# A change to a kernel

A Trainium2 kernel in raw Bass. Each change is traced through the code before it is run; then its result is given, and at the end why.

## The inputs

From the reference program:

~~~python
kernel_name = 'mk_adj_ffn_d2_adj_r2_dc3b48'
~~~

The reference program's inputs, by name, type and shape:

~~~text
x: float32 [32, 256, 128]
adj: float32 [32, 256, 256]
L0_gnn_W_rel: float32 [128, 128]
L0_gnn_b_rel: float32 [128]
L0_gnn_W_root: float32 [128, 128]
L0_gnn_ln_gamma: float32 [128]
L0_gnn_ln_beta: float32 [128]
L0_ffn_Wr: float32 [128, 8]
L0_ffn_br: float32 [8]
L0_ffn_W1: float32 [8, 128, 256]
L0_ffn_b1: float32 [8, 256]
L0_ffn_W2: float32 [8, 256, 128]
L0_ffn_b2: float32 [8, 128]
L0_ffn_gamma: float32 [128]
L0_ffn_beta: float32 [128]
L1_gnn_W_t: float32 [128, 128]
L1_gnn_b_t: float32 [128]
L1_gnn_W_h: float32 [128, 128]
L1_gnn_theta: float32 [128, 128]
L1_ffn_router_w: float32 [8, 128]
L1_ffn_w1: float32 [8, 341, 128]
L1_ffn_w2: float32 [8, 128, 341]
L1_ffn_w3: float32 [8, 341, 128]
~~~

## The kernel

This version passes the check below. Parts that the changes do not touch are left out, as marked.

~~~python
import concourse.bass as bass
from concourse import mybir
from contextlib import ExitStack
P = 128
UNROLL = 4
PEEL = 12
LN_EPS = 1e-5
DEG_EPS = 1e-6
def pipeline(eng, count, lag, step, peel=PEEL, until=None, later=None, start=0):
    whole = count // UNROLL
    for n in range(start, peel):
        step(n, n % UNROLL)
    for first, end, do in ((peel, whole * UNROLL, step),) if until is None else ((peel, until, step), (until, whole * UNROLL, later)):
        with eng.Fori(first // UNROLL, end // UNROLL) as g:
            for u in range(UNROLL):
                do(g * UNROLL + u, u)
    for n in range(whole * UNROLL, count + lag):
        do(n, n % UNROLL)
def for_more(eng, first, end, step):
    with eng.Fori(first // UNROLL, end // UNROLL) as g:
        for u in range(UNROLL):
            step(g * UNROLL + u, u)
# ... lines 23 to 27 left out
def build(nc, x, adj, W_rel, b_rel, W_root, g_gamma, g_beta, Wr, br, W1, b1, W2, b2, f_gamma, f_beta,
# ... lines 29 to 32 left out
    AX = mybir.AxisListType
    B, S, D = x.shape
    T = S // P
    NT = B * T
    E, _, F = W1.shape
    FC = F // P
    K = 2
# ... lines 40 to 43 left out
    BLOCKS = 2
    NTB = NT // BLOCKS
    NGB = NTB * K + E
    NG = BLOCKS * NGB
# ... lines 48 to 51 left out
    with ctx:
# ... lines 53 to 56 left out
        def sem(name):
            return ctx.enter_context(nc.semaphore(name))
# ... lines 59 to 61 left out
        X = sb("X", [P, NT, D])
        HB = B // BLOCKS
# ... lines 64 to 69 left out
        hold = sb("hold", [1, 3])
# ... lines 71 to 81 left out
        ones = sb("ones", [P, P])
# ... lines 83 to 113 left out
        nbc = sb("nbc", [P, BLOCKS * NQ, 2, T])
        tri = sb("tri", [P, P])
        etab = sb("etab", [P, NG])
        etab_i = sb("etab_i", [1, NG + 8], mybir.dt.int32)
        etab_f = sb("etab_f", [1, NG + 8])
        gidx = sb("gidx", [P, NGB])
        tok_id = sb("tok_id", [P, NT])
        pad_row = sb("pad_row", [P, ROW])
        slots_dram = dram("slots_dram", (NG * P, ROW))
        y_dram = dram("y_dram", (K * NT * P, D))
        slot_i = sb("slot_i", [P, NT, K], mybir.dt.int32)
        scatter_i = sb("scatter_i", [P, NG], mybir.dt.int32)
        isk1 = sb("isk1", [P, 4, 1])
        gate = sb("gate", [P, NG])
        W1b = sb("W1b", [P, 4, K, F])
        W2b = sb("W2b", [P, 4, K, FC, D])
        gT = sb("gT", [P, 2, K, FC, S])
# ... lines 131 to 155 left out
        PS = pb("PS", [P, 8, 512])
        ps = [PS[:, i] for i in range(8)]
# ... lines 158 to 169 left out
        w13_raw += [w2flat[:, 2 * K * F:2 * K * F + W13]]
# ... lines 171 to 173 left out
        ajflat = AJ[:].rearrange("p a t s -> p (a t s)")
        dd, oo, mn, ee = [ajflat[:, i * 512:(i + 1) * 512].rearrange("p (a t c) -> p a t c", a=2, t=T) for i in range(4)]
        SR = NTB * E
# ... lines 177 to 182 stand in the diff
            def carve(*shape):
                n = 1
                for d in shape:
# ... lines 186 to 201 left out
        v_ = [in_xp(NTB) for _ in range(8)]
        cnt = [in_xp(E) for _ in range(6)]
# ... lines 204 to 206 left out
        z_y1, z_y2, z_sum = ya[:, 0, 0:2 * D], ybb[:, 0, 0:2 * D], ya[:, 1, 0:2 * D]
        def tokens(t, m):
            return t[:, bass.ds(m * T, T), :]
        def tile(t, m):
            return t[:, bass.ds(m, 1), :].rearrange("p o c -> p (o c)")
        s_id = sem("s_id"); s_ones = sem("s_ones"); s_row = sem("s_row"); s_wg = sem("s_wg"); s_colp = sem("s_colp"); s_col = sem("s_col"); s_cen = sem("s_cen"); s_mix = sem("s_mix"); s_wgp = sem("s_wgp"); s_wgm = sem("s_wgm")
        x_in = [sem(f"x_in{i}") for i in range(4)]
        adj_in = [sem(f"adj_in{i}") for i in range(4)]
        at_ps = sem("at_ps"); at_sb = sem("at_sb"); at_out = [sem(f"at_out{i}") for i in range(4)]
        stat = sem("stat"); pow0 = sem("pow0"); q_rdy = sem("q_rdy")
        ab_a = sem("ab_a"); nb1 = sem("nb1"); f_nb = sem("f_nb"); z_rdy = sem("z_rdy"); xx_rdy = sem("xx_rdy")
        z_ps = sem("z_ps"); hT_rdy = sem("hT_rdy"); hr_ps = sem("hr_ps"); hr_rdy = sem("hr_rdy")
        cv_ps = sem("cv_ps"); cv_read = sem("cv_read"); x1_rdy = sem("x1_rdy"); stat1 = sem("stat1"); q1_rdy = sem("q1_rdy"); pow1 = sem("pow1")
        xp_rdy = sem("xp_rdy"); xp_ps = sem("xp_ps"); xp_sb = sem("xp_sb")
        s_cst = sem("s_cst"); rlink = sem("rlink"); route0_ps = sem("route0_ps"); route0_in = sem("route0_in"); r_sub = sem("r_sub"); r_exp = sem("r_exp")
        r_b2 = sem("r_b2"); r_b2w = sem("r_b2w"); r_b2d = sem("r_b2d"); r_b2b = sem("r_b2b"); r_eidx = sem("r_eidx")
        w_in = [sem(f"w_in{i}") for i in range(4)]
        f_h = sem("f_h"); f_g = sem("f_g"); f_y = sem("f_y"); f_xn = sem("f_xn"); f_xb = sem("f_xb"); f_xbeta = sem("f_xbeta")
        f_sum = sem("f_sum"); f_st = sem("f_st"); f_q = sem("f_q"); f_pow = sem("f_pow"); f_n = sem("f_n"); f_gm = sem("f_gm"); x2_rdy = sem("x2_rdy")
        s_wc = sem("s_wc"); c_deg = sem("c_deg"); c_norm = sem("c_norm")
        ws_in = sem("ws_in")
        wp_ps = sem("wp_ps"); wp_sb = sem("wp_sb")
        at_in = [sem(f"at_in{i}") for i in range(4)]
        c_st = sem("c_st"); c_q = sem("c_q"); c_pow = sem("c_pow"); c_z = sem("c_z"); c_zt = sem("c_zt"); c_xT = sem("c_xT"); c_p = sem("c_p")
# ... lines 231 to 237 stand in the diff
        e_xt = sem("e_xt"); e_xT = sem("e_xT"); e_is = sem("e_is"); e_gate = sem("e_gate"); e_h = sem("e_h"); e_silu = sem("e_silu"); e_hh = sem("e_hh")
        e_ht = sem("e_ht"); e_hT = sem("e_hT"); e_y = sem("e_y"); e_ys = sem("e_ys"); e_sc = [sem(f"e_sc{i}") for i in range(4)]
        o_in = [sem(f"o_in{i}") for i in range(4)]; o_b = sem("o_b"); o_out = [sem(f"o_out{i}") for i in range(4)]
        z_in = sem("z_in"); z_b = sem("z_b"); z_out = sem("z_out")
# ... lines 242 to 251 left out
        LAG4 = M_LGC
        START2 = (0, 2 * HB + M_X3 - 1)
        START3 = (START2[0] + HB, START2[1] + HB)
# ... lines 255 to 260 stand in the diff
            return half * NQ + n - lag - half * HB
        def over_halves(ffn0, gnn1, t):
            for half in range(BLOCKS):
                n = t - START2[half] + half * HB
                if half * HB <= n < (half + 1) * HB + LAG3:
                    ffn0(n, half)
# ... lines 267 to 274 stand in the diff
            sp.dma_start(rows[0:1, :], g_gamma.rearrange("(a c) -> a c", a=1)).then_inc(s_row, 16)
            sp.dma_start(rows[1:2, :], g_beta.rearrange("(a c) -> a c", a=1)).then_inc(s_row, 16)
            sp.dma_start(rows[2:10, :], router_w).then_inc(s_row, 16)
            def load_raw(e):
                for i, w in enumerate((w1, w3)):
# ... lines 280 to 283 left out
            def load(n, u):
                if live(n, 0, B):
                    reused(sp, q_rdy, n, 4, per=3)
                    sp.dma_start(tokens(X, n), x[bass.ds(n, 1)].rearrange("o (p t) c -> p (o t) c", p=P)).then_inc(x_in[u], 16)
                m = n - L_ADJ
                if live(n, L_ADJ, B):
                    v = (u - L_ADJ) % 4
                    reused(sp, at_ps, m, 4)
                    sp.dma_start(AJ[:, v], adj[bass.ds(m, 1)].rearrange("o (p t) j -> p (o t) j", p=P)).then_inc(adj_in[v], 16)
                if isinstance(n, int) and n in range(4, 4 + 2 * E, 2):
                    load_raw(n // 2 - 2)
                m = n - L_STORE
                if live(n, L_STORE, B):
                    v = (u - L_STORE) % 4
                    sp.wait_ge(at_sb, m + 1)
                    sp.dma_start(adjT_dram[bass.ds(m, 1)].rearrange("o p f -> p (o f)"), AT[:, v].rearrange("p t i -> p (t i)")).then_inc(at_out[v], 16)
                if live(n, 0, B):
                    if isinstance(n, int) and n == 1:
                        sp.dma_start(Wr_sb[:], Wr).then_inc(s_cst, 16)
                        for i, w in enumerate((theta, W_h, W_t)):
# ... lines 304 to 310 left out
                    if isinstance(n, int) and n == 0:
# ... lines 312 to 314 left out
            pipeline(sp, B, L_STORE, load, peel=20)
            sp.wait_ge(r_eidx, 1)
            def load_b2(n):
                sp.dma_start(b2b[:, bass.ds(n, 4)].rearrange("p b c -> p (b c)"), b2w_dram[bass.ds(n, 4)].rearrange("b c -> (b c)").unsqueeze(0).to_broadcast([P, 4 * D])).then_inc(r_b2b, 16)
            def load_experts(n):
# ... lines 320 to 327 left out
                for k, e in enumerate((both % E, both // E)):
                    sp.dma_start(W1b[:, u, k], W1[bass.ds(e, 1)].rearrange("o d f -> d (o f)")).then_inc(w_in[u], 16)
                    sp.dma_start(W2b[:, u, k], W2[bass.ds(e, 1)].rearrange("o (c p) d -> p (o c) d", p=P)).then_inc(w_in[u], 16)
# ... lines 331 to 336 left out
            def load_pad(block, part):
                first = (block * NGB + part * (NGB // 4)) * P
                sp.dma_start(slots_dram[first:first + NGB // 4 * P].rearrange("(g p) c -> p g c", p=P),
                             pad_row[:].unsqueeze(1).to_broadcast([P, NGB // 4, ROW])).then_inc(d_pad[block], 16)
            sp.wait_ge(pad_out, 4)
            for half in range(BLOCKS):
                base = half * HB
                for n in range(base + 4 * half, base + HB):
# ... lines 345 to 352 left out
                for n in range(base + 4, base + HB):
                    load_adjT(n)
                    if half == 0 and n >= HB - 4:
                        load_experts(n + 4)
                if half == 0:
                    for n in range(HB, HB + 4):
                        load_adjT(n)
            sp.wait_ge(d_sc[0], 16 * K * NTB)
            def load_slots(n, u):
                reused(sp, e_gate, n, 4, per=2)
                reused(sp, e_xt, n, 4)
                sp.dma_start(XS[:, u], slots_dram[bass.ds(n * P, P)]).then_inc(e_in[u], 16)
            pipeline(sp, NGB, 0, load_slots, peel=4)
            sp.wait_ge(d_sc[1], 16 * K * NTB)
            for_more(sp, NGB, GIVEN, load_slots)
            for u in range(4):
                sp.wait_ge(e_sc[u], 16 * (NGB // 4))
# ... lines 370 to 386 stand in the diff
            sp.wait_ge(z_out, 16 * (NTB // 2))
            def load_y(n, u):
                if live(n, 0, NTB // 4):
                    if not isinstance(n, int) or n >= 4:
                        sp.wait_ge(o_out[u], (n - u) * 4)
                    sp.dma_start(ya[:, u].rearrange("p (b t c) -> p b t c", t=T, c=D), y_dram[bass.ds(n * 4 * P + NTB * P, 4 * P)].rearrange("(b p t) c -> p b t c", p=P, t=T)).then_inc(o_in[u], 16)
                    sp.dma_start(ybb[:, u].rearrange("p (b t c) -> p b t c", t=T, c=D), y_dram[bass.ds(n * 4 * P + (NTB + NT) * P, 4 * P)].rearrange("(b p t) c -> p b t c", p=P, t=T)).then_inc(o_in[u], 16)
            pipeline(sp, NTB // 4, 0, load_y, peel=4)
        @block.gpsimd
        def _(gp):
# ... lines 397 to 399 left out
            gp.memset(ones[:], 1.0).then_inc(s_ones, 1)
# ... lines 401 to 409 left out
            gp.iota(gidx[:], pattern=[[1, NGB]], base=0, channel_multiplier=0, allow_small_or_imprecise_dtypes=True).then_inc(pad_out, 1)
            gp.iota(tok_id[:].rearrange("p (b t) -> p b t", t=T), pattern=[[T * P, B], [1, T]], base=0, channel_multiplier=T, allow_small_or_imprecise_dtypes=True).then_inc(pad_out, 1)
            gp.affine_select(out=tri[:], in_=ones[:], compare_op=ALU.is_gt, fill=0.0, base=0,
# ... lines 413 to 417 left out
            def step(n, u):
                if live(n, 0, B):
# ... lines 420 to 423 left out
                    gp.tensor_tensor(ab[:, u, 0], q[:, u, 0], ones[:, 0:T], ALU.add)
                    gp.tensor_tensor(ab[:, u, 1], q[:, u, 0], nm[:, u], ALU.mult).then_inc(ab_a, 1)
                m = n - L_XX
                if live(n, L_XX, B):
# ... lines 428 to 430 left out
                    for t in range(T):
                        last = gp.tensor_scalar(xx[:, v, t], X[:, m * T + t], ab[:, v, 0, t:t + 1], ab[:, v, 1, t:t + 1], ALU.mult, ALU.add)
                    last.then_inc(xx_rdy, 1)
                m = n - L_X1
                if live(n, L_X1, B):
                    gp.wait_ge(q1_rdy, (m + 1) * 2)
                    gp.tensor_tensor(rstd1[:, bass.ds(m * T, T)], q1[:, (u - L_X1) % 2], minus_half[:, 0:T], ALU.pow).then_inc(pow1, 1)
                    gp.wait_ge(pow1, m + 1)
                    gp.tensor_tensor(bias1[:, bass.ds(m * T, T)], rstd1[:, bass.ds(m * T, T)], nm1[:, (u - L_X1) % 2], ALU.mult).then_inc(nb1, 1)
            for n in range(B + LAG1):
                step(n, n % UNROLL)
# ... lines 442 to 448 left out
            def ffn0(n, half):
# ... lines 450 to 455 left out
                if within(n, L_SUM, half):
                    v = m % 4
                    reused(gp, x2_rdy, m, 4)
                    gp.tensor_tensor(xbeta[:, v], tokens(X, m), fbet[:].unsqueeze(1).to_broadcast([P, T, D]), ALU.add).then_inc(f_xbeta, 1)
# ... lines 460 to 463 left out
            def dispatch(j, ks=range(K)):
                gp.wait_ge(q_done, 1 + j // NTB)
                for k in ks:
                    gp.indirect_dma_start(slots_dram, bass.IndirectOffsetOnAxis(ap=slot_i[:, j, k:k + 1].bitcast(mybir.dt.uint32), axis=0),
                                          rows_sb[:, j], None).then_inc(d_sc[j // NTB], 16)
            def gnn1(n, half):
                m = n - M_Z
                if within(n, M_Z, half) and half == 0:
# ... lines 472 to 474 left out
                    for t in range(T):
                        last = gp.tensor_scalar(z[:, m % 2, t], X[:, m * T + t], rstd[:, at, 0, t:t + 1], nbc[:, at, 0, t:t + 1], ALU.mult, ALU.add)
                    last.then_inc(c_z, 1)
                m = n - M_X3
                if within(n, M_X3, half) and half == 0:
                    gp.wait_ge(c_exp, m + 1)
                    gp.wait_ge(c_t2, m + 1)
                    gp.tensor_tensor(tokens(X, m), tokens(X, m), ee[:, m % 2], ALU.add).then_inc(x3_rdy, 1)
# ... lines 483 to 493 left out
            for t in range(TICKS):
                over_halves(ffn0, gnn1, t)
# ... lines 496 to 502 stand in the diff
                v = m % 4
                gp.wait_ge(e_ys, m + 1)
                if m >= 4:
                    gp.wait_ge(e_sc[v], m // 4 * 16)
# ... lines 507 to 514 stand in the diff
        @block.scalar
        def _(act):
            act.wait_ge(s_colp, 1)
# ... lines 518 to 525 left out
            def step(n, u):
                m = n - L_XPT
                if live(n, L_XPT, B):
                    act.wait_ge(xp_ps, m + 1)
                    act.activation(X0T[:, bass.ds(m * S, S)], ps_xp[:, 0:S], ACT.Identity, accum_out=tok_sum[:, bass.ds(m, 1)]).then_inc(xp_sb, 1)
                m = n - L_XP
                if live(n, L_XP, B):
# ... lines 533 to 535 left out
                    for t in range(T):
                        last = act.activation(xp[:, v % 2, t], tile(X, m * T + t), ACT.Identity, scale=rstd1[:, bass.ds(m * T + t, 1)], bias=bias1[:, bass.ds(m * T + t, 1)])
# ... lines 538 to 545 left out
                if live(n, L_AT, B):
# ... lines 547 to 549 left out
                    if not isinstance(m, int) or m >= 4:
# ... lines 551 to 558 left out
            def turned_out(e):
# ... lines 560 to 564 left out
                act.activation(w2T[0:HL, e, HC - 1], p2[0:HL, (HC - 1) * D:HC * D], ACT.Copy).then_inc(wp_sb, 1)
            pipeline(act, B, LAG1 - 2, step)
            for n in range(B + LAG1 - 2, B + LAG1):
                turned_out(n - (B + LAG1 - 2))
                step(n, n % UNROLL)
# ... lines 570 to 583 left out
            def ffn0(n, half):
# ... lines 585 to 591 left out
                if within(n, 0, half):
# ... lines 593 to 602 left out
                    for k in range(K):
                        act.wait_ge(f_h, n * K + k + 1)
                        for c in range(FC):
                            act.activation(gT[:, n % 2, k, c], ps[2 + n % 2 * K + k][:, c * S:(c + 1) * S], ACT.Gelu, bias=b1s[:, n, k, c:c + 1]).then_inc(f_g, 1)
            def route_exp(b):
                act.wait_ge(q_sub, b + 1)
                act.activation(R_of[b][1], R_of[b][0], ACT.Exp).then_inc(q_exp, 1)
# ... lines 610 to 658 left out
            def ffn1(n, u):
                m = n - N_MUL
                if live(n, N_MUL, NG):
                    v = (u - N_MUL) % 4
                    act.wait_ge(e_h, m + 1)
                    reused(act, e_hh, m, 2)
                    act.activation(sg[:, v % 2], ps[1 + v % 2][:, 0:H], ACT.Silu).then_inc(e_silu, 1)
                m = n - N_Y
                if live(n, N_Y, NG):
                    v = (u - N_Y) % 4
                    act.wait_ge(e_y, m + 1)
                    act.wait_ge(e_gate, (m + 1) * 2)
                    if not isinstance(m, int) or m >= RING:
                        act.wait_ge(e_sc[v], (m - v) * 4 + 16 - RING * 4)
                    act.activation(YS[:, m % RING] if isinstance(m, int) else YS[:, bass.ds(m % RING, 1)].rearrange("p o c -> p (o c)"), ps[6 + v % 2][:, 0:D], ACT.Copy, scale=gate[:, bass.ds(m, 1)]).then_inc(e_ys, 1)
                m = n - N_HT
                if live(n, N_HT, NG):
                    v = (u - N_HT) % 4
                    act.wait_ge(e_ht, m + 1)
                    reused(act, e_y, m, 2)
                    act.activation(hhT[:, v % 2].rearrange("p c s -> p (c s)"), ps[5][:, 0:HC * P], ACT.Copy).then_inc(e_hT, 1)
# ... lines 680 to 684 left out
            def store(n, u):
                act.wait_ge(o_b, n * 2 + 2)
                act.dma_start(out[bass.ds(n * 2 + B // BLOCKS, 2)].rearrange("b (p t) c -> p b t c", p=P), ya[:, u].rearrange("p (b t c) -> p b t c", t=T, c=D)).then_inc(o_out[u], 16)
            pipeline(act, NTB // 4, 0, store, peel=4)
            for u in range(4):
                act.wait_ge(o_out[u], 16 * (NTB // 16))
            act.wait_ge(z_out, 16 * (NTB // 2))
        @block.vector
        def _(dve):
# ... lines 694 to 701 left out
            def step(n, u):
# ... lines 703 to 706 left out
                if new:
                    held(x_in[u], (n - u) * 4 + 16)
                    for t in range(T):
                        dve.bn_stats(st[:, u % 2, t], tile(X, n * T + t)).then_inc(stat, 1)
                if old:
                    dve.wait_ge(xx_rdy, m + 1)
                    dve.wait_ge(cv_ps, m + 1)
                    dve.scalar_tensor_tensor(tokens(X, m), pc[:, :, 0:D], 0.0, xx[:, v], ALU.max, ALU.add).then_inc(x1_rdy, 1)
# ... lines 715 to 718 left out
                if old:
                    dve.wait_ge(x1_rdy, m + 1)
                    dve.tensor_scalar(deg[:, bass.ds(m * T, T)], pc[:, :, D:D + 1].rearrange("p t o -> p (t o)"), 1.0, None, ALU.mult).then_inc(cv_read, 1)
                    for t in range(T):
                        dve.bn_stats(st1[:, v % 2, t], tile(X, m * T + t)).then_inc(stat1, 1)
# ... lines 724 to 784 left out
            dve.tensor_copy(ohT[:], ps[3][0:E, 128:128 + K * B]).then_inc(route0_in, 1)
# ... lines 786 to 795 left out
            for c in range(FC):
                dve.tensor_copy(b1s[:, :, :, c:c + 1].rearrange("p b k o -> p k (b o)"), ps[7][:, 256 + c * K * B:256 + (c + 1) * K * B].rearrange("p (k b) -> p k b", k=K))
            dve.wait_ge(route0_ps, PS_DENSE)
            link(dve.tensor_copy(wk[:].rearrange("p b k -> p k b"), ps[3][:, 384:384 + K * B].rearrange("p (k b) -> p k b", k=K)))
            dve.tensor_copy(wd8[:], ps[3][0:E, 448:448 + B]).then_inc(route0_in, 1)
            dve.memset(hold[:], 0.0).then_inc(route0_in, 1)
            def ffn0(n, half):
# ... lines 803 to 805 left out
                py = ps[(1, 6)[m % 2]].rearrange("p (k t c) -> p k t c", k=K, t=T)
# ... lines 807 to 816 left out
                if old:
                    dve.wait_ge(f_gm, k + 1)
                    dve.wait_ge(f_xbeta, k + 1)
                    dve.tensor_tensor(tokens(X, k), yb[:, w], xbeta[:, w], ALU.add).then_inc(x2_rdy, 1)
# ... lines 821 to 831 left out
            def qlink_(ins):
                qlinks[0] += 1
                ins.then_inc(qlink, 1)
                dve.wait_ge(qlink, qlinks[0])
            def oe(v, n=NTB):
                return v.unsqueeze(2).to_broadcast([P, n, E])
            def ot(v, n=NTB):
                return v.unsqueeze(1).to_broadcast([P, n, E])
            def of_block(t, b):
                return t[:, b * NTB:(b + 1) * NTB]
            top = [v_[2], v_[3]]
            def route_logits(b):
                R = R_of[b]
                dve.wait_ge(c_lg, (b + 1) * HB)
                qlink_(dve.tensor_reduce(v_[0], lgt[b], AX.X, ALU.max))
# ... lines 847 to 915 stand in the diff
                qlink_(dve.tensor_scalar(etab_f[:, N_Y + b * NGB:N_Y + (b + 1) * NGB], etab_b[0:1], float(E), None, ALU.mult))
                now = etab_f[:, N_H + b * NGB:N_H + (b + 1) * NGB]
                qlink_(dve.tensor_tensor(now, now, etab_b[0:1], ALU.add))
                qlink_(dve.tensor_copy(etab_i[:, steps], etab_f[:, steps]))
                if b == 0:
                    qlink_(dve.memset(etab_i[:, 0:N_H], 0))
# ... lines 922 to 927 stand in the diff
                m = n - M_LGC
                if within(n, M_LGC, half):
                    at = m % HB * T
# ... lines 931 to 935 left out
                if within(n, M_X3, half) and half > 0:
                    dve.wait_ge(c_exp, j + 1)
                    dve.wait_ge(c_t2, j + 1)
                    dve.tensor_tensor(tokens(X, j), tokens(X, j), ee[:, j % 2], ALU.add).then_inc(x3_rdy, 1)
                if new:
                    dve.wait_ge(x2_rdy, n + 1)
                    for t in range(T):
                        dve.bn_stats(stc[:, at % 2, 0, t], X[:, n * T + t]).then_inc(c_st, 1)
# ... lines 944 to 953 left out
                if old:
                    held(x3_rdy, k + 1, 1)
                    for t in range(T):
                        dve.bn_stats(stc[:, at % 2, 1, t], X[:, k * T + t]).then_inc(c_st3, 1)
# ... lines 958 to 977 left out
                if mid:
# ... lines 979 to 981 left out
                    dve.scalar_tensor_tensor(tokens(X, m), oo[:, m % 2], 0.0, tokens(X, m), ALU.max, ALU.add).then_inc(c_t2, 1)
            for t in range(TICKS):
                over_halves(ffn0, gnn1, t)
                if t == ROUTING:
                    dve.wait_ge(pad_out, 6)
# ... lines 987 to 1012 stand in the diff
                    v = (u - N_MUL) % 4
                    dve.wait_ge(e_silu, m + 1)
                    reused(dve, e_ht, m, 2)
                    dve.tensor_tensor(hh[:, v % 2, 0:H], ps[3 + v % 2][:, 0:H], sg[:, v % 2], ALU.mult).then_inc(e_hh, 1)
                m = n - N_XT
                if live(n, N_XT, NG):
                    v = (u - N_XT) % 4
                    dve.wait_ge(e_xt, m + 1)
                    reused(dve, e_h, m, 2)
                    dve.tensor_copy(xsT[:, v % 2], ps[0][:, 0:P]).then_inc(e_xT, 1)
                    dve.tensor_scalar(isk1[:, v], XS[:, v, D + 2:D + 3], etab[:, bass.ds(m, 1)], None, ALU.is_equal).then_inc(e_is, 1)
                m = n - N_XT
                if live(n, N_XT, NG):
                    v = (u - N_XT) % 4
# ... lines 1027 to 1046 stand in the diff
                dve.wait_ge(o_in[u], (n - u) * 8 + 32)
                dve.tensor_tensor(ybb[:, u], ybb[:, u], ya[:, u], ALU.add).then_inc(o_b, 1)
                dve.wait_ge(o_b, n * 2 + 1)
                dve.tensor_tensor(ya[:, u], ybb[:, u], X[:, bass.ds(n * 4 + NTB, 4), :].rearrange("p t c -> p (t c)"), ALU.add).then_inc(o_b, 1)
            pipeline(dve, NTB // 4, 0, last_sum, peel=4)
        @block.tensor
        def _(pe):
# ... lines 1054 to 1107 left out
            def turn(e):
# ... lines 1109 to 1114 left out
                if e >= 2:
                    pe.wait_ge(wp_sb, e - 1)
# ... lines 1117 to 1124 left out
            pipeline(pe, B, LAG1 - 3, step)
            for n in range(B + LAG1 - 3, B + LAG1):
                turn(n - (B + LAG1 - 3)) if n < B + LAG1 - 1 else None
                step(n, n % UNROLL)
# ... lines 1129 to 1134 left out
            pe.matmul(ps[3][0:B, 0:E], ones[0:B, 0:B], rt[3][:], start=True, stop=True).then_inc(route0_ps, 1)
# ... lines 1136 to 1138 left out
            pe.matmul(ps[7][:, 64:64 + B], ones[0:B, :], each_e[:, 0], start=True, stop=False)
            pe.matmul(ps[7][:, 64:64 + B], times_E[:], each_e[:, 1], start=False, stop=True).then_inc(route0_ps, 1)
            for k in range(K):
# ... lines 1142 to 1145 left out
            for c in range(FC):
                last = pe.matmul(ps[7][:, 256 + c * K * B:256 + (c + 1) * K * B], b1_sb[:, c * P:(c + 1) * P], ohT[:], start=True, stop=True)
            last.then_inc(route0_ps, 1)
            pe.wait_ge(route0_in, IN_WEIGHT)
            pe.matmul(ps[3][:, 384:384 + K * B], ones[0:B, :], each_w[:].rearrange("p k b -> p (k b)"), start=True, stop=True)
# ... lines 1151 to 1155 left out
            pe.wait_ge(wp_sb, E)
# ... lines 1157 to 1164 left out
            def ffn0(n, half):
                if within(n, 0, half):
                    if n == HB:
                        pe.wait_ge(c_pr, HB)
                    pe.wait_ge(w_in[n % 4], n // 4 * 64 + 64)
                    reused(pe, f_g, n, 2, per=K * FC)
                    for k in range(K):
                        for c in range(FC):
                            last = pe.matmul(ps[2 + n % 2 * K + k][:, c * S:(c + 1) * S], W1b[:, n % 4, k, c * P:(c + 1) * P], X0T[:, n * S:(n + 1) * S], start=True, stop=True)
                        last.then_inc(f_h, 1)
                m = n - L_Y
                if within(n, L_Y, half):
                    if m == HB:
                        pe.wait_ge(c_o, HB * 3)
                    pe.wait_ge(f_g, (m + 1) * K * FC)
                    reused(pe, f_sum, m, 2, per=2)
                    for k in range(K):
                        for t in range(T):
                            at = (k * T + t) * D
                            for c in range(FC):
                                last = pe.matmul(ps[(1, 6)[m % 2]][:, at:at + D], gT[:, m % 2, k, c, t * P:(t + 1) * P], W2b[:, m % 4, k, c], start=(c == 0), stop=(c == FC - 1))
                    last.then_inc(f_y, 1)
# ... lines 1187 to 1194 stand in the diff
                    at = nth(n, M_ZT, half)
                    if at > 0:
                        pe.wait_ge(c_xT, at)
# ... lines 1198 to 1204 stand in the diff
                    if second:
                        m = n - M_Z3T
                        pe.wait_ge(c_z3, m + 1)
# ... lines 1208 to 1229 left out
                if within(n, M_P, half):
                    at = nth(n, M_P, half)
                    pp = PS[:, 2 + 2 * (m % 2):4 + 2 * (m % 2)]
                    if m % HB == 0:
                        pe.wait_ge(c_wc, 1)
                        pe.wait_ge(f_sum, (m + HB) * 2)
# ... lines 1236 to 1238 left out
                        last = pe.matmul(pp[:, t, 0:3 * D], turned[:, at % 2, t * P:(t + 1) * P], Wc[:].rearrange("p a c -> p (a c)"), start=True, stop=True)
                    last.then_inc(c_p, 1)
            for t in range(TICKS):
# ... lines 1242 to 1250 stand in the diff
                e_of_h, e_of_y = both % E, both // E
                m = n - N_Y
                if live(n, N_Y, NG):
                    v = (u - N_Y) % 4
                    pe.wait_ge(e_hT, m + 1)
                    reused(pe, e_ys, m, 2)
                    for c in range(HC):
                        h = P if c < HC - 1 else HL
                        last = pe.matmul(ps[6 + v % 2][:, 0:D], hhT[0:h, v % 2, c], w2T[0:h, bass.ds(e_of_y, 1), c].rearrange("p o d -> p (o d)"), start=(c == 0), stop=(c == HC - 1))
                    last.then_inc(e_y, 1)
                m = n - N_XT
                if live(n, N_XT, NG):
                    v = (u - N_XT) % 4
                    pe.wait_ge(e_in[v], (m - v) * 4 + 16)
                    reused(pe, e_xT, m, 1)
                    pe.transpose(ps[0][:, 0:P], XS[:, v, 0:D], ident[:]).then_inc(e_xt, 1)
                m = n - N_HT
                if live(n, N_HT, NG):
                    v = (u - N_HT) % 4
                    pe.wait_ge(e_hh, m + 1)
                    reused(pe, e_hT, m, 1)
                    for c in range(HC):
                        last = pe.transpose(ps[5][:, c * P:(c + 1) * P], hh[:, v % 2, c * P:(c + 1) * P], ident[:])
                    last.then_inc(e_ht, 1)
                m = n - N_H
                if live(n, N_H, NG):
                    v = (u - N_H) % 4
                    pe.wait_ge(e_xT, m + 1)
                    reused(pe, e_silu, m, 2)
# ... lines 1280 to 1286 stand in the diff
def kernel(**inputs):
    import numpy as _np
    import concourse.bacc as _bacc
# ... lines 1290 to 1301 left out
~~~

## The check

Each version is built for the chip and then run in the instruction-level simulator with its race detector on. The run must end, and the outputs must be finite and agree with the reference within bounds. A version can fail by a data race, a semaphore race, a deadlock, NaN or inf, wrong values, a read of memory that it has not written, or a refusal by the build. The simulator fills memory that was never written with NaN and refuses most reads of bytes that still belong to an earlier tile.

## Change 1, to the kernel above

~~~diff
--- before.py
+++ after.py
@@ -177,6 +177,7 @@
         b2half = [b2flat[:, b * 8 * SR:(b + 1) * 8 * SR] for b in range(BLOCKS)]
         lgt = [h[:, 0:SR].rearrange("p (t e) -> p t e", e=E) for h in b2half]
         R_of = [[h[:, SR * (i + 1):SR * (i + 2)].rearrange("p (t e) -> p t e", e=E) for i in range(7)] for h in b2half]
+        ranks_in = [(ps[0][:, 0:SR], ps[0][:, SR:2 * SR]), (ps[0][:, P:P + SR], ps[6][:, P:P + SR])]
         etmp_of = [h[:, SR * 3:SR * 3 + NGB * E].rearrange("p (g e) -> p g e", e=E) for h in b2half]
         def carver(flat):
             at = [0]
@@ -231,7 +232,7 @@
         c_f1 = sem("c_f1"); c_pr = sem("c_pr"); c_hom = sem("c_hom"); c_o = sem("c_o"); c_mn = sem("c_mn"); c_exp = sem("c_exp")
         c_t2 = sem("c_t2"); x3_rdy = sem("x3_rdy"); c_st3 = sem("c_st3"); c_z3 = sem("c_z3"); c_nb = sem("c_nb"); c_wcp = sem("c_wcp"); c_wc = sem("c_wc");
         c_lgp = sem("c_lgp"); c_lg = sem("c_lg")
-        qlink = sem("qlink"); q_sub = sem("q_sub"); q_exp = sem("q_exp"); q_M = sem("q_M"); q_rank = sem("q_rank"); q_read = sem("q_read"); q_done = sem("q_done"); q_etab = sem("q_etab")
+        qlink = sem("qlink"); q_sub = sem("q_sub"); q_exp = sem("q_exp"); q_M = sem("q_M"); q_rank = sem("q_rank"); q_took = sem("q_took"); q_read = sem("q_read"); q_done = sem("q_done"); q_etab = sem("q_etab")
         pad_out = sem("pad_out"); d_pad = [sem(f"d_pad{i}") for i in range(BLOCKS)]
         d_sc = [sem(f"d_sc{i}") for i in range(BLOCKS)]
         e_in = [sem(f"e_in{i}") for i in range(4)]
@@ -255,6 +256,7 @@
         TICKS = START3[1] + HB + LAG4
         ROUTING = START3[0] + HB + LAG4 - 1
         ROUTED = ROUTING + 5
+        DISPATCHED = TICKS - 6
         def within(n, lag, half):
             return half * HB <= n - lag < (half + 1) * HB
         def nth(n, lag, half):
@@ -267,8 +269,11 @@
                 n = t - START3[half] + half * HB
                 if half * HB <= n < (half + 1) * HB + LAG4:
                     gnn1(n, half)
-        GIVEN = NG - 2 * NTB
-        SPREAD = 56
+        PER_SUM = 3
+        GIVEN = NG - PER_SUM * HB
+        RANKS1 = 9
+        DISPATCH1 = 17
+        UNROLLED = 28
         N_XT, N_H, N_MUL, N_HT, N_Y, N_SC = 1, 2, 3, 4, 5, 6
         @block.sync
         def _(sp):
@@ -370,17 +375,16 @@
             def store_sum(j):
                 sp.wait_ge(z_b, j * 2 + 2)
                 sp.dma_start(out[bass.ds(j, 1)].rearrange("b (p t) c -> p (b t) c", p=P), z_sum.rearrange("p (t c) -> p t c", c=D)).then_inc(z_out, 16)
-            def load_slots_and_y(n, u):
-                load_slots(n, u)
-                if u == 1:
-                    j = (n - 1 - GIVEN) // 4
-                    if not isinstance(n, int):
+            def load_first_y(j):
+                for k, ybuf in enumerate((z_y1, z_y2)):
+                    sp.dma_start(ybuf.rearrange("p (t c) -> p t c", c=D), y_dram[j * T * P + k * NT * P:(j + 1) * T * P + k * NT * P].rearrange("(p t) c -> p t c", p=P)).then_inc(z_in, 16)
+            for n in range(GIVEN, NG):
+                load_slots(n, n % UNROLL)
+                if (n - GIVEN) % PER_SUM == 0:
+                    j = (n - GIVEN) // PER_SUM
+                    if j > 0:
                         store_sum(j - 1)
-                    for k, ybuf in enumerate((z_y1, z_y2)):
-                        sp.dma_start(ybuf.rearrange("p (t c) -> p t c", c=D), y_dram[bass.ds(j * T * P + k * NT * P, T * P)].rearrange("(p t) c -> p t c", p=P)).then_inc(z_in, 16)
-            for u in range(UNROLL):
-                load_slots_and_y(GIVEN + u, u)
-            for_more(sp, GIVEN + 4, NG, load_slots_and_y)
+                    load_first_y(j)
             store_sum(NTB // 2 - 1)
             for u in range(4):
                 sp.wait_ge(e_sc[u], 16 * (NG // 4))
@@ -496,7 +500,7 @@
                 if t == ROUTED:
                     gp.wait_ge(d_pad[0], 4 * 16)
                 if t >= ROUTED:
-                    for j in range((t - ROUTED) * NTB // (TICKS - ROUTED), (t - ROUTED + 1) * NTB // (TICKS - ROUTED)):
+                    for j in range((t - ROUTED) * NTB // (DISPATCHED - ROUTED), min((t - ROUTED + 1) * NTB // (DISPATCHED - ROUTED), NTB)):
                         dispatch(j)
             gp.wait_ge(d_pad[1], 4 * 16)
             def give(m):
@@ -507,8 +511,8 @@
                 gp.indirect_dma_start(y_dram, bass.IndirectOffsetOnAxis(ap=scatter_i[:, m:m + 1].bitcast(mybir.dt.uint32), axis=0),
                                       YS[:, m % RING], None, bounds_check=K * NT * P - 1, oob_is_err=False).then_inc(e_sc[v], 16)
             for n in range(NG + N_SC):
-                if n < SPREAD:
-                    for i in range(n * NTB * K // SPREAD, (n + 1) * NTB * K // SPREAD):
+                if n >= DISPATCH1:
+                    for i in range((n - DISPATCH1) * 11 // 4, min((n - DISPATCH1 + 1) * 11 // 4, NTB * K)):
                         dispatch(NTB + i // K, (i % K,))
                 if n >= N_SC:
                     give(n - N_SC)
@@ -847,69 +851,79 @@
                 dve.tensor_tensor(R[0], lgt[b], oe(v_[0]), ALU.subtract).then_inc(q_sub, 1)
             def route_probs(b):
                 R = R_of[b]
-                hot = [R[2], R[3]]
                 dve.wait_ge(q_exp, b + 1)
                 qlink_(dve.tensor_reduce(v_[0], R[1], AX.X, ALU.add))
                 qlink_(dve.reciprocal(v_[1], v_[0]))
                 qlink_(dve.tensor_tensor(R[0], R[1], oe(v_[1]), ALU.mult))
-            def route_top(b, k):
+            def top_mask(b, k):
                 R = R_of[b]
-                hot = [R[2], R[3]]
                 qlink_(dve.tensor_reduce(top[k], R[0], AX.X, ALU.max))
                 qlink_(dve.tensor_tensor(R[1], R[0], oe(top[k]), ALU.is_equal))
+            def top_first(b, k):
+                R = R_of[b]
                 qlink_(dve.tensor_tensor(R[1], R[1], ot(rank_e[:]), ALU.mult))
                 qlink_(dve.tensor_reduce(v_[4 + k], R[1], AX.X, ALU.max))
-                qlink_(dve.tensor_tensor(hot[k], R[1], oe(v_[4 + k]), ALU.is_equal))
+            def top_hot(b, k):
+                R = R_of[b]
+                qlink_(dve.tensor_tensor(R[2 + k], R[1], oe(v_[4 + k]), ALU.is_equal))
                 if k == 0:
-                    qlink_(dve.scalar_tensor_tensor(R[0], hot[k], -2.0, R[0], ALU.mult, ALU.add))
+                    qlink_(dve.scalar_tensor_tensor(R[0], R[2], -2.0, R[0], ALU.mult, ALU.add))
             def route_chosen(b):
                 R = R_of[b]
-                hot = [R[2], R[3]]
-                dve.tensor_tensor(R[4], hot[0], hot[1], ALU.add).then_inc(q_M, 1)
+                dve.tensor_tensor(R[4], R[2], R[3], ALU.add).then_inc(q_M, 1)
+            def route_gates(b):
                 qlink_(dve.tensor_tensor(v_[0], top[0], top[1], ALU.add))
                 qlink_(dve.tensor_scalar(v_[1], v_[0], 1e-9, None, ALU.add))
                 qlink_(dve.reciprocal(v_[0], v_[1]))
                 qlink_(dve.tensor_tensor(v_[6], top[0], v_[0], ALU.mult))
                 qlink_(dve.tensor_tensor(v_[7], top[1], v_[0], ALU.mult))
+            def route_payload(b):
                 dve.tensor_copy(col(of_block(rows_sb, b), D), v_[7])
                 dve.tensor_tensor(col(of_block(rows_sb, b), D + 1), v_[6], v_[7], ALU.subtract)
                 dve.tensor_scalar(col(of_block(rows_sb, b), D + 2), v_[4], -1.0, float(E), ALU.mult, ALU.add)
                 dve.tensor_scalar(col(of_block(rows_sb, b), D + 3), of_block(tok_id, b), float(NT * P), None, ALU.add)
-            def route_counts(b):
+            def ranks_taken(b):
                 R = R_of[b]
-                hot = [R[2], R[3]]
                 dve.wait_ge(q_rank, b + 1)
-                tot = ps[0][:, NTB * E:2 * NTB * E].rearrange("p (t e) -> p t e", e=E)
-                qlink_(dve.tensor_copy(R[5], tot))
+                qlink_(dve.tensor_copy(R[5], ranks_in[b][1].rearrange("p (t e) -> p t e", e=E)))
+                qlink_(dve.tensor_copy(R[0], ranks_in[b][0].rearrange("p (t e) -> p t e", e=E)))
+                dve.memset(hold[:], 0.0).then_inc(q_took, 1)
+            def counts_scan(b):
+                R = R_of[b]
                 for e in range(E):
                     dve.tensor_tensor_scan(col(R[6], e), ones[:, 0:NTB], col(R[5], e), 0.0, ALU.mult, ALU.add).then_inc(q_read, 1)
+            def counts_tiles(b):
+                R = R_of[b]
                 dve.wait_ge(q_read, (b + 1) * E)
                 qlink_(dve.tensor_tensor(R[5], R[6], R[5], ALU.subtract))
                 last_t = R[6][:, NTB - 1:NTB].rearrange("p o e -> p (o e)")
                 qlink_(dve.tensor_scalar(cnt[0], last_t, float(P - 1), None, ALU.add))
                 qlink_(dve.tensor_copy(cnt_i, cnt[0]))
                 qlink_(dve.tensor_scalar(cnt_i, cnt_i, P.bit_length() - 1, None, ALU.logical_shift_right))
+            def counts_first(b):
                 qlink_(dve.tensor_copy(cnt[1], cnt_i))
                 qlink_(dve.tensor_tensor_scan(cnt[2], ones[:, 0:E], cnt[1], 0.0, ALU.mult, ALU.add))
                 qlink_(dve.tensor_tensor(cnt[3], cnt[2], cnt[1], ALU.subtract))
                 qlink_(dve.tensor_scalar(cnt[4], cnt[3], float(P), float(b * NGB * P), ALU.mult, ALU.add))
-            def route_slots(b):
+            def slots_all(b):
                 R = R_of[b]
-                hot = [R[2], R[3]]
                 qlink_(dve.tensor_tensor(R[5], R[5], ot(cnt[4]), ALU.add))
-                qlink_(dve.tensor_tensor(R[5], ps[0][:, 0:NTB * E].rearrange("p (t e) -> p t e", e=E), R[5], ALU.add))
-                for k in range(K):
-                    qlink_(dve.tensor_tensor(R[6], R[5], hot[k], ALU.mult))
-                    qlink_(dve.tensor_reduce(v_[k], R[6], AX.X, ALU.add))
-                    qlink_(dve.tensor_copy(col(of_block(slot_i, b), k), v_[k]))
-                dve.memset(hold[:], 0.0).then_inc(q_done, 1)
-            def route_table(b):
+                qlink_(dve.tensor_tensor(R[5], R[0], R[5], ALU.add))
+            def slots_of(b, k):
                 R = R_of[b]
-                hot = [R[2], R[3]]
+                qlink_(dve.tensor_tensor(R[6], R[5], R[2 + k], ALU.mult))
+                qlink_(dve.tensor_reduce(v_[k], R[6], AX.X, ALU.add))
+                qlink_(dve.tensor_copy(col(of_block(slot_i, b), k), v_[k]))
+                if k == K - 1:
+                    dve.memset(hold[:], 0.0).then_inc(q_done, 1)
+            def table_after(b):
+                qlink_(dve.tensor_tensor(etmp_of[b], oe(gidx[:], NGB), ot(cnt[2], NGB), ALU.is_ge))
+            def table_expert(b):
                 etab_b = etab[:, b * NGB:(b + 1) * NGB]
-                qlink_(dve.tensor_tensor(etmp_of[b], oe(gidx[:], NGB), ot(cnt[2], NGB), ALU.is_ge))
                 qlink_(dve.tensor_reduce(etab_b, etmp_of[b], AX.X, ALU.add))
                 qlink_(dve.tensor_scalar(etab_b, etab_b, float(E - 1), None, ALU.min))
+            def table_steps(b):
+                etab_b = etab[:, b * NGB:(b + 1) * NGB]
                 steps = slice(b * NGB + N_H, (b + 1) * NGB + N_Y)
                 if b == 0:
                     qlink_(dve.memset(etab_f[:], 0.0))
@@ -922,6 +936,27 @@
                 else:
                     qlink_(dve.memset(etab_i[:, NG + N_Y:], 0))
                 dve.memset(hold[:], 0.0).then_inc(q_etab, 1)
+            def of_chosen(b):
+                route_chosen(b)
+                route_gates(b)
+                route_payload(b)
+            def of_top(b, k):
+                top_mask(b, k)
+                top_first(b, k)
+                top_hot(b, k)
+            def of_counts(b):
+                ranks_taken(b)
+                counts_scan(b)
+                counts_tiles(b)
+                counts_first(b)
+            def of_slots(b):
+                slots_all(b)
+                slots_of(b, 0)
+                slots_of(b, 1)
+            def of_table(b):
+                table_after(b)
+                table_expert(b)
+                table_steps(b)
             def col(t, c):
                 return t[:, :, c:c + 1].rearrange("p t c -> p (t c)")
             def gnn1(n, half):
@@ -987,26 +1022,52 @@
                     route_logits(0)
                 if t == ROUTING + 1:
                     route_probs(0)
-                    route_top(0, 0)
+                    of_top(0, 0)
                 if t == ROUTING + 2:
-                    route_top(0, 1)
-                    route_chosen(0)
+                    of_top(0, 1)
+                    of_chosen(0)
                 if t == ROUTING + 3:
-                    route_counts(0)
+                    of_counts(0)
                 if t == ROUTING + 4:
-                    route_slots(0)
+                    of_slots(0)
                 if t == ROUTING + 5:
-                    route_table(0)
+                    of_table(0)
             dve.wait_ge(f_xb, B)
+            route_logits(1)
             qlink_(dve.memset(hh[:, :, H:HC * P], 0.0))
-            route_logits(1)
-            route_probs(1)
-            route_top(1, 0)
-            route_top(1, 1)
-            route_chosen(1)
-            route_counts(1)
-            route_slots(1)
-            route_table(1)
+            def second_route(n):
+                if n == 1:
+                    route_probs(1)
+                elif n in (2, 5):
+                    top_mask(1, n // 3)
+                elif n in (3, 6):
+                    top_first(1, n // 3 - 1)
+                elif n in (4, 7):
+                    top_hot(1, n // 3 - 1)
+                    if n == 7:
+                        route_chosen(1)
+                elif n == 8:
+                    route_gates(1)
+                elif n == RANKS1:
+                    ranks_taken(1)
+                elif n == RANKS1 + 1:
+                    route_payload(1)
+                elif n == RANKS1 + 2:
+                    counts_scan(1)
+                elif n == RANKS1 + 3:
+                    counts_tiles(1)
+                elif n == RANKS1 + 4:
+                    counts_first(1)
+                elif n == RANKS1 + 5:
+                    slots_all(1)
+                elif n in (RANKS1 + 6, RANKS1 + 7):
+                    slots_of(1, n - RANKS1 - 6)
+                elif n == RANKS1 + 8:
+                    table_after(1)
+                elif n == RANKS1 + 9:
+                    table_expert(1)
+                elif n == RANKS1 + 10:
+                    table_steps(1)
             def ffn1(n, u):
                 m = n - N_MUL
                 if live(n, N_MUL, NG):
@@ -1027,20 +1088,21 @@
                     dve.wait_ge(e_is, m + 1)
                     dve.scalar_tensor_tensor(gate[:, bass.ds(m, 1)], isk1[:, v], XS[:, v, D + 1:D + 2], XS[:, v, D:D + 1], ALU.mult, ALU.add).then_inc(e_gate, 1)
                     dve.scalar_tensor_tensor(scatter_i[:, bass.ds(m, 1)], isk1[:, v], -float(NT * P), XS[:, v, D + 3:D + 4], ALU.mult, ALU.add).then_inc(e_gate, 1)
-            pipeline(dve, GIVEN, 0, ffn1)
-            def ffn1_and_sum(n, u):
-                ffn1(n, u)
-                if u == 3:
-                    j = (n - 3 - GIVEN) // 4
-                    dve.wait_ge(z_in, j * 32 + 32)
-                    if not isinstance(n, int):
-                        dve.wait_ge(z_out, j * 16)
-                    dve.tensor_tensor(z_sum, z_y1, z_y2, ALU.add).then_inc(z_b, 1)
-                    dve.wait_ge(z_b, j * 2 + 1)
-                    dve.tensor_tensor(z_sum, z_sum, X[:, bass.ds(j * T, T), :].rearrange("p t c -> p (t c)"), ALU.add).then_inc(z_b, 1)
-            for u in range(UNROLL):
-                ffn1_and_sum(GIVEN + u, u)
-            for_more(dve, GIVEN + 4, NG, ffn1_and_sum)
+            for n in range(UNROLLED):
+                ffn1(n, n % UNROLL)
+                second_route(n)
+            for_more(dve, UNROLLED, GIVEN, ffn1)
+            def first_sum(j):
+                dve.wait_ge(z_in, j * 32 + 32)
+                if j > 0:
+                    dve.wait_ge(z_out, j * 16)
+                dve.tensor_tensor(z_sum, z_y1, z_y2, ALU.add).then_inc(z_b, 1)
+                dve.wait_ge(z_b, j * 2 + 1)
+                dve.tensor_tensor(z_sum, z_sum, X[:, j * T:(j + 1) * T, :].rearrange("p t c -> p (t c)"), ALU.add).then_inc(z_b, 1)
+            for n in range(GIVEN, NG):
+                ffn1(n, n % UNROLL)
+                if (n - GIVEN) % PER_SUM == PER_SUM - 1:
+                    first_sum((n - GIVEN) // PER_SUM)
             for n in range(NG, NG + N_SC):
                 ffn1(n, n % UNROLL)
             def last_sum(n, u):
@@ -1187,8 +1249,8 @@
             def ranks(b):
                 chosen = R_of[b][4].rearrange("p t e -> p (t e)")
                 pe.wait_ge(q_M, b + 1)
-                pe.matmul(ps[0][:, 0:NTB * E], tri[:], chosen, start=True, stop=True)
-                pe.matmul(ps[0][:, NTB * E:2 * NTB * E], ones[:], chosen, start=True, stop=True).then_inc(q_rank, 1)
+                pe.matmul(ranks_in[b][0], tri[:], chosen, start=True, stop=True)
+                pe.matmul(ranks_in[b][1], ones[:], chosen, start=True, stop=True).then_inc(q_rank, 1)
             def gnn1(n, half):
                 first, second = within(n, M_ZT, half), within(n, M_Z3T, half)
                 if first or second:
@@ -1198,7 +1260,7 @@
                     if first:
                         m = n - M_ZT
                         if m == HB:
-                            pe.wait_ge(q_done, 1)
+                            pe.wait_ge(q_took, 1)
                         pe.wait_ge(c_z, m + 1)
                         for t in range(T):
                             last = pe.transpose(ps[0][:, t * P:(t + 1) * P], z[:, m % 2, t], ident[:])
@@ -1242,9 +1304,7 @@
                 if t == ROUTING + 3:
                     ranks(0)
                 over_halves(ffn0, gnn1, t)
-            ranks(1)
-            pe.wait_ge(q_etab, BLOCKS)
-            pe.wait_ge(wp_sb, E)
+            pe.wait_ge(q_etab, 1)
             pe.wait_ge(wp_sb, E)
             def ffn1(n, u):
                 both = pe.value_load(etab_i[0:1, bass.ds(n, 1)], min_val=0, max_val=E * E - 1)
@@ -1280,7 +1340,17 @@
                     reused(pe, e_hh, m, 2)
                     pe.matmul(ps[1 + v % 2][:, 0:H], xsT[:, v % 2], w1T[:, bass.ds(e_of_h, 1)].rearrange("p o h -> p (o h)"), start=True, stop=True)
                     pe.matmul(ps[3 + v % 2][:, 0:H], xsT[:, v % 2], w3T[:, bass.ds(e_of_h, 1)].rearrange("p o h -> p (o h)"), start=True, stop=True).then_inc(e_h, 1)
-            pipeline(pe, NG, N_SC, ffn1)
+            for n in range(UNROLLED):
+                ffn1(n, n % UNROLL)
+                if n == RANKS1:
+                    pe.wait_ge(e_xT, n)
+                    pe.wait_ge(e_ys, n - N_Y + 1)
+                    ranks(1)
+            for_more(pe, UNROLLED, NGB, ffn1)
+            pe.wait_ge(q_etab, BLOCKS)
+            for_more(pe, NGB, NG, ffn1)
+            for n in range(NG, NG + N_SC):
+                ffn1(n, n % UNROLL)
 _INS = ['x', 'adj', 'L0_gnn_W_rel', 'L0_gnn_b_rel', 'L0_gnn_W_root', 'L0_gnn_ln_gamma', 'L0_gnn_ln_beta', 'L0_ffn_Wr',
         'L0_ffn_br', 'L0_ffn_W1', 'L0_ffn_b1', 'L0_ffn_W2', 'L0_ffn_b2', 'L0_ffn_gamma', 'L0_ffn_beta', 'L1_gnn_W_t',
         'L1_gnn_b_t', 'L1_gnn_W_h', 'L1_gnn_theta', 'L1_ffn_router_w', 'L1_ffn_w1', 'L1_ffn_w2', 'L1_ffn_w3']
~~~

### Trace

1. Hunks in order.
 - `ranks_in`: block 0 uses ps[0] at 0:SR and SR:2SR; block 1 uses ps[0] and ps[6], both at P:P+SR.
 - New semaphore `q_took`.
 - `DISPATCHED`, `PER_SUM`, `GIVEN`, `RANKS1`, `DISPATCH1` and `UNROLLED` are added or altered.
 - Sync: the `z_y1/z_y2` loads and `store_sum` now run once per three groups.
 - GpSimd: both dispatch schedules change.
 - Vector: routing is split up; `ranks_taken` copies the ranks into R[5] and R[0]; block 1's routing runs between `ffn1` steps; first sums run every third step.
 - Tensor: `ranks` uses the new outputs; at m == HB it waits on `q_took`; `ffn1` starts after `q_etab` 1, with `ranks(1)` after step 9 and the `q_etab` 2 wait at step NGB.

2. Shapes. `py` as (k t c) in one bank and `2*SR` in one bank fit E=8, T=2, D=128, B=32. Then NT=64, NTB=32, HB=16, SR=256, NGB=72, NG=144 and GIVEN=144-48=96. P:P+SR is 128:384, inside a 512-word bank. Loops 28..72, 72..144 and 28..96 all divide by 4. Shapes close.

3. Does the first half of the table suffice for PE steps 0..71? Block 0 writes `etab_i` at 2:77 and zeros 0:2. Step 71 needs the H expert of m=69 and the Y expert of m=66, both block 0. Block 1 writes 74:149, and PE waits `q_etab` 2 before step 72. Words 74:77 of `etab_f` keep block 0's Y part, because the memset is only for b == 0, and block 1's H part is added to it. Disjoint and ordered.

4. Is ps[0] free for m == HB after `q_took` 1? `ranks_taken(0)` copies both rank arrays through `qlink_`, each of which waits, and then increments `q_took`. `slots_all` reads R[0], not PSUM. R[0] held probabilities last used by `top_mask(b, 1)`. `etmp_of` begins at SR*3, which is R[2], and is written after `slots_of` has used R[2] and R[3]. Closed.

5. Dispatch of block 1: at n=17 the range is 0..1, at n=18 it is 2..4, at n=40 it is range(63, 64), and at n=41 it is range(66, 64), empty. All 64 are issued once. The n=17 dispatch waits `q_done` 2, given by DVE at n=16 (`slots_of(1,1)`). DVE step 16 needs products through m=13; give(10) was issued at gp n=16, and nothing printed makes DVE step 16 need give(11). Payload columns are written at n=10, before `q_done`. SP needs `d_sc[1]` only before slot 72. No cycle.

6. Block 0 dispatch is capped with `min(..., NTB)` and runs in ticks ROUTED to DISPATCHED. It starts after `q_done` 1 at ROUTING+4. All 32 tiles are covered.

7. First sums. SP at n=96 issues `load_first_y(0)`, after `e_sc[u]` reached 16*18 for block 0. DVE sums j=0 after step 98. SP at n=99 loads slot 99, waits `z_b` 2, stores, and loads j=1. DVE j=1 at n=101 waits `z_in` 64 and `z_out` 16. Last: SP n=141 loads j=15, DVE n=143 sums it, and `store_sum(15)` follows. DVE step 98 needs slot 97 at most, already issued. Sixteen sums equal NTB//2. Closed.

8. Early start of PE `ffn1`: H at step 2 waits `e_xT` 1, which DVE gives only after its ticks and `route_logits(1)`, itself after `c_lg` 2*HB. The first transpose into ps[0] at step 1 has only `e_in[0]` ahead of it. The last reader of ps[0] in the ticks is in left-out lines, so nothing is concluded there.

9. Inserted `ranks(1)`: can the three engines meet? PE finishes `ffn1(9)` (XT m=8, HT m=6, Y m=4), then waits `e_xT` 9 and `e_ys` 5. DVE gives `e_xT` 9 in its own step 9, before `ranks_taken(1)`; ScalarE gives `e_ys` 5 from Y m=4. `q_M` 2 came at DVE n=7. No deadlock, and the earlier readers of banks 0 and 6 are finished before the rank matmuls write them.

10. What holds PE back after `ranks(1)` while DVE reads? DVE waits `q_rank` 2, copies ps[6][:,128:384] to R[5], then ps[0][:,128:384] to R[0], then increments `q_took` to 2. No printed PE line waits for `q_took` 2. PE step 10 runs in the order Y, XT, HT, H.
 - Y m=5 writes ps[7]. It needs `e_hT` 6, which comes from ScalarE, and an older `e_ys`. Neither depends on the DVE copies.
 - XT m=9 does `pe.transpose(ps[0][:, 0:P], XS[:, v, 0:D], ident[:])`. Its waits are `e_in[1]` and `reused(pe, e_xT, m, 1)`, that is `e_xT` 9, which PE had already passed before `ranks(1)`.
 - `e_in[1]` for slot 9 rests on `e_gate` 12, given at DVE step 6.
 So this transpose can be issued directly behind the rank matmuls and Y m=5, while DVE is still copying from bank 0.

11. Could a later wait cover it? HT m=7 waits `e_hh` 8, from DVE step 10, which follows `ranks_taken(1)`. That wait orders PE step 11, including Y m=6 into ps[6], after both copies, so bank 6 closes. It stands behind XT m=9 in PE's order, so bank 0 does not close.

12. Do disjoint columns rescue bank 0? The transpose writes 0:128 and DVE reads 128:384, so no bytes overlap. The Trainium skill's PSUM page states that a TensorE write and a VectorE read of one bank × quadrant collide even at disjoint columns, and that guarding must go by bank. The output covers all 128 partitions, as does the read, so every quadrant is shared. The bank-0 read is one 256-column DVE copy, the second of the two, against a transpose that has only Y m=5 and the step's waits ahead of it; overlap is possible.

13. Weighing. Tables, dispatch, sums and `q_took` at HB trace clean. The remaining fault is the bank-0 conflict between PE's step-10 transpose (m=9) and `ranks_taken(1)`'s second copy, unordered by any semaphore. Values would probably still agree, since the bytes are disjoint, so the expected report is a PSUM bank race. The residual doubt is whether the detector compares banks or only bytes.

Verdict before the run: it fails with a data race (chance of passing: 27 in 100).

### Result

The version failed with a data race.

~~~text
PsumBankConflict: PSUM bank conflict (core 0): DVE READ(PS) and the earlier PE WRITE(PS) both use PSUM bank 0, partitions 0-31, and nothing orders them: the earlier instruction is PE instruction #1435 and engine DVE is only synchronized with PE instructions through #1431.
Prior Instruction I-12100 :  PE Matmult wait:S[e_xT]>=9 out=[dt.float32@PS_set:[[4096, 128], [1, 128]]] in=[dt.float32@ident_set:[[128, 128], [1, 128]], dt.float32@W2b_set+132:[[2048, 128], [1, 128]]] start_tensor_calc=True stop_tensor_calc=True is_transpose=True tile_size=(128, 128) tile_position=(0, 0)  update:S[e_xt]++1
Current Instruction I-8910 : DVE TensorCopy wait:S[qlink]>=68 out=[dt.float32@b2b_set+2304:[[4096, 128], [1, 256]]] in=[dt.float32@PS_set+128:[[4096, 128], [1, 256]]]  update:S[qlink]++1
  Fil
~~~

## Trying a fix

Trace step 10 found it. PE Matmult I-12100, waiting `e_xT` >= 9, is the m=9 transpose; DVE TensorCopy I-8910 reads `PS_set+128` into `b2b_set+2304`, which is `R[0]` of block 1. Bank 0 stays guarded if PE awaits `q_took` 2 behind `ranks(1)`; `q_took` 1 already guards block 0.

~~~diff
--- before.py
+++ after.py
@@ -1347,4 +1347,5 @@
                     pe.wait_ge(e_ys, n - N_Y + 1)
                     ranks(1)
+                    pe.wait_ge(q_took, 2)
             for_more(pe, UNROLLED, NGB, ffn1)
             pe.wait_ge(q_etab, BLOCKS)
~~~

The second increment of `q_took` follows both rank copies, each awaited through `qlink_`, so every later PE write to bank 0 or bank 6 is ordered after them. The new risk is a deadlock: DVE reaches `ranks_taken(1)` after its step 9, whose inputs PE steps up to 9 and ScalarE supply, so none closes. A fault behind the first one, likely in left-out lines or the late sums, remains the main doubt. Chance of passing: 86 in 100.

The patched version passed the check.

The run confirms that the added wait clears the report, and that no deadlock or second fault shows; it was not run on a chip. The patch cures the fault. It holds slightly more than needed: Y m=5 in PE step 10 writes `ps[7]` and now waits too. Placed between that product and the XT transpose of the same step, the wait would by the code still order every write to banks 0 and 6 and would not hold that product. The rest of the change stays.

## Why change 1 failed

The Trainium skill's PSUM page decides it: a TensorE write and a VectorE read of one bank × quadrant must be ordered, whatever the columns. Before the change `pe.wait_ge(q_etab, BLOCKS)` stood behind `ranks(1)` and ahead of all of `ffn1`, so block 1's rank reads had ended. By that page, overlapping accesses raise `PSUM_COLLISION` and mostly give the reader wrong data, so on a chip the copied ranks would be at risk.

The trace in hindsight. Steps 10 and 12 decided it and hold.

Step 9, "HT m=6": with N_HT = 4, step 9 has HT m=5.

Step 8, "has only `e_in[0]` ahead of it": `pe.wait_ge(q_etab, 1)` also stands ahead. The step left earlier ps[0] readers open; the patched version's run reports no conflict there.

Step 11, "orders PE step 11, including Y m=6 into ps[6]": its premise is that HT m=7 comes first, but Y precedes HT within a step. Y m=6 rests on `e_hT` 7, hence on `e_hh` 7 from DVE's `ffn1(9)`, before `ranks_taken(1)`. By the code bank 6 was open too, though no run reported it; the added wait closes it.

Step 13, "Values would probably still agree, since the bytes are disjoint": by the skill's PSUM page colliding reads mostly return wrong data even at disjoint columns, so for a chip that ground does not hold. The result settles the step's doubt: the detector compares banks.

To carry over. When a one-off PSUM use is inserted into a software pipeline, find for each bank × quadrant it borrows the next access by an engine other than the reader, here a TensorE write, and check that something orders that access after the borrower's last read, even if the columns are disjoint. Respect the order of stages within one step.
